# Flamingo layer: gated rotary cross-attention followed by a gated GELU feed-forward

A Trainium2 kernel in raw Bass, and a series of changes to it. Each change is traced through the code, then its result is given.

The kernel software-pipelines eight tiles through `run_steps`: in step k the engines handle the maxima of tile k + 1, the scores, Exp and weighting of tile k, and the finishing of tile k - 1. PE writes eight PSUM banks: two `exp_ps`, two `max_ps`, two `pv_ps`, `misc_a` and `misc_b`. VectorE reduces the maxima and divides, ScalarE runs Exp and evacuates banks, Pool does elementwise adds, subtracts and multiplies, and SP moves the split operands through DRAM. After the tiles, a feed-forward loop of eight iterations reuses `max_ps` and `exp_ps` for `gate_and_up` and the `pv_ps` and `misc` banks for `down`. Every cross-engine order is a semaphore count that is written by hand, such as `reduced`, `exp_done`, `gelu_ready` and `act_ready`.

## The inputs

The reference program's inputs, by name, type and shape:

~~~text
x: float32 [16, 64, 256]
ctx_2048: float32 [16, 64, 256]
g_xattn: float32 [1]
g_ffn: float32 [1]
L0_xattn_Wq: float32 [64, 64]
L0_xattn_bq: float32 [64]
L0_xattn_Wk: float32 [64, 64]
L0_xattn_bk: float32 [64]
L0_xattn_Wv: float32 [64, 64]
L0_xattn_bv: float32 [64]
L0_xattn_Wo: float32 [64, 64]
L0_xattn_bo: float32 [64]
L0_ffn_w_gating: float32 [2, 256, 1024]
L0_ffn_w_linear: float32 [1024, 256]
~~~

## The kernel

This version passes the check below. Parts that the changes do not touch are left out, as marked.

~~~python
from contextlib import ExitStack
import numpy as np
import concourse.bass as bass
from concourse import mybir
ALU = mybir.AluOpType
ACT = mybir.ActivationFunctionType
AX = mybir.AxisListType
F32 = mybir.dt.float32
BF16 = mybir.dt.bfloat16
I32 = mybir.dt.int32
I16 = mybir.dt.int16
B, CH, T = 16, 64, 256
H, D = 8, 8
HID = 1024
P = 128
TILES = B // 2
UNITS = 2 * H
KC = T // P
EPS = 1e-5
SCORE_SCALE = 1.0 / float(np.sqrt(np.float32(D)))
Q_TERMS = (0, 0, 0, 1, 1, 2)
K_TERMS = (0, 1, 2, 0, 1, 0)
TERMS = len(Q_TERMS)
MAX_ROW = 64
F_CH = HID // P
DIRECT_AT, OUT_AT, TURN_AT, ROTATED_AT, V_AT = 3, 7, 10, 11, 14
PAIRS = F_CH // 2
ROWS = TILES * P
HALF = ROWS // 2
HEAD_ORDER = (0, 2, 4, 6, 1, 3, 5, 7)
# ... lines 31 to 36 left out
def rope_tables():
    theta = (1.0 / np.float32(10000.0) ** (np.arange(0, D // 2, 2, dtype=np.float32) / np.float32(D // 2)))
    angle = np.arange(T, dtype=np.float32)[None, :] * theta.astype(np.float32)[:, None]
    cos, sin = np.ones((D, T), np.float32), np.zeros((D, T), np.float32)
    for d in range(D // 2):
        cos[d] = np.cos(angle[d % 2])
        sin[d] = np.sin(angle[d % 2]) * (-1.0 if d < 2 else 1.0)
    return np.tile(cos, (P // D, 1)), np.tile(sin, (P // D, 1))
def rope_partner():
    d = np.arange(CH) % D
    return np.arange(CH) - d + np.where(d < D // 2, (d + 2) % 4, d)
def flamingo_layer(nc, x, ctx, g_xattn, g_ffn, w_heads, b_heads, wo_bv, w_gating, w_linear, cos_sin, ident, ones, out):
# ... lines 49 to 51 left out
    parts_dram = nc.dram_tensor("parts_dram", (2, 2, P, TERMS, T), BF16, kind="Internal").ap()
    with ExitStack() as stack:
        def sb(name, shape, dt):
            return stack.enter_context(nc.sbuf_tensor(name, shape, dt))
        def sem(name):
            return stack.enter_context(nc.semaphore(name))
# ... lines 58 to 116 left out
        def bank(name):
            return stack.enter_context(nc.psum_tensor(name, [P, 512], F32))
        exp_ps = [bank(f"exp_ps{n}") for n in range(2)]
        max_ps = [bank(f"max_ps{n}") for n in range(2)]
        pv_ps = [bank(f"pv_ps{n}") for n in range(2)]
        misc_a = bank("misc_a")
        misc_b = bank("misc_b")
        ffn_ps = (max_ps, exp_ps)
        def scores_ps(i, u):
            return (exp_ps + max_ps)[u % 4] if is_step(i, TILES - 1) else exp_ps[u % 2]
        turned_max = [bank[0:2 * UNITS, 0:P // 2].bitcast(BF16) for bank in (misc_b, misc_a)]
        down_banks = (*pv_ps, misc_a, misc_b)
        def turned_rows(bank):
            return bank[:].bitcast(BF16).rearrange("p (c r) -> p c r", c=KC)
        x_early = sem("x_early")
        x_loaded = sem("x_loaded")
        w_loaded = sem("w_loaded")
        consts_loaded = sem("consts_loaded")
        g_loaded = sem("g_loaded")
# ... lines 136 to 181 left out
        xnb_ready = sem("xnb_ready")
        xt_done = sem("xt_done")
        xt_ready = sem("xt_ready")
        up_done = sem("up_done")
        gelu_ready = sem("gelu_ready")
        act_ready = sem("act_ready")
        sum_ready = sem("sum_ready")
        act8_ready = sem("act8_ready")
        last_act8_ready = sem("last_act8_ready")
        down_done = sem("down_done")
        ffnb_ready = sem("ffnb_ready")
        out_ready = sem("out_ready")
        out_stored = sem("out_stored")
        EARLY = 2
        W_DMAS = 5
        CONST_DMAS = 5
        PARTS_STORED = 6 * 16
        EXPANDED = 3 * 16
        NEWTON_STEPS = 3
        LN_STEPS = 6 + 4 * NEWTON_STEPS
        def wait(eng, s, count):
            if isinstance(count, int) and count <= 0:
                return
            eng.wait_ge(s, count)
        def cols(i, n):
            return bass.ds(i * n, n)
        def run_steps(eng, step):
            def one(k, known):
                step(k, known % 2, *(0 <= known + ahead < TILES for ahead in (3, 2, 1, 0, -1)))
            for k in range(-3, 1):
                one(k, k)
            with eng.Fori(1, TILES - 4, 2) as k:
                one(k, 1)
                one(k + 1, 2)
            for k in range(TILES - 3, TILES):
                one(k, k)
        def is_step(k, *steps):
            return isinstance(k, int) and k in steps
        def rsqrt_start(eng, s, count, moments, norm):
            value, half, y, _ = norm
            eng.tensor_scalar(value, moments, EPS, None, ALU.add).then_inc(s, 1)
            eng.tensor_scalar(half, moments, EPS, -0.5, ALU.add, ALU.mult).then_inc(s, 1)
            eng.wait_ge(s, count + 1)
            eng.tensor_scalar(y.bitcast(I32), value.bitcast(I32), 1, None, ALU.logical_shift_right).then_inc(s, 1)
            eng.wait_ge(s, count + 3)
            eng.tensor_scalar(y.bitcast(I32), y.bitcast(I32), -1.0, float(0x5F3759DF), ALU.mult, ALU.add).then_inc(s, 1)
        def rsqrt_newton(eng, s, count, norm):
            _, half, y, work = norm
            eng.wait_ge(s, count)
            if y.shape[1] == 1:
                eng.scalar_tensor_tensor(work, y, y, half, ALU.mult, ALU.mult).then_inc(s, 1)
                eng.wait_ge(s, count + 1)
            else:
                eng.tensor_tensor(work, y, y, ALU.mult).then_inc(s, 1)
                eng.wait_ge(s, count + 1)
                count += 1
                eng.tensor_tensor(work, work, half, ALU.mult).then_inc(s, 1)
                eng.wait_ge(s, count + 1)
            eng.scalar_tensor_tensor(y, work, 1.5, y, ALU.add, ALU.mult).then_inc(s, 1)
        def round_hidden(eng, m, ready):
            eng.wait_ge(sum_ready, m + 1)
            at = m % PAIRS * 2 * HALF
            eng.tensor_tensor(act8[m // PAIRS][:, at:at + 2 * HALF], act_sum[:, m % 2], act_pow[:, m % 2],
                              ALU.subtract).then_inc(ready, 1)
        def store(eng, s, b):
            eng.dma_start(out_tiles[s][:, 2 * b:2 * b + 2, :], x_sb[64 * s:64 * s + 64, 2 * b * T:(2 * b + 2) * T]
                          .rearrange("c (i t) -> c i t", t=T)).then_inc(out_stored, 16)
        block = stack.enter_context(nc.Block())
        @block.sync
        def _(sp):
            def load_tiles(dst, src, first, last, loaded):
                for s in range(2):
                    sp.dma_start(dst[64 * s:64 * s + 64, first * T:last * T].rearrange("c (i t) -> c i t", t=T),
                                 src[s][:, first:last, :]).then_inc(loaded, 16)
            load_tiles(x_sb, x_tiles, 0, EARLY, x_early)
            load_tiles(ctx_sb, ctx_tiles, 0, EARLY, ctx_early)
            sp.wait_ge(w_loaded, 16 * W_DMAS)
            load_tiles(x_sb, x_tiles, EARLY, TILES, x_loaded)
            load_tiles(ctx_sb, ctx_tiles, EARLY, TILES, ctx_loaded)
            sp.wait_ge(zeroed_v, 2)
            for g in range(4):
                sp.dma_start(w_out[32 * g:32 * g + 16, :], wo_bv[16 * g:16 * g + 16, :]).then_inc(consts_loaded, 16)
            sp.dma_start(ident_f[:], ident).then_inc(consts_loaded, 16)
            def fetch_ctx(i, p):
                wait(sp, v_done, i - 1)
                for s in range(2):
                    src = ctx_tiles[s][:, bass.ds(i, 1), :].rearrange("c i t -> c (i t)")
                    sp.dma_start(ctx_v[p][64 * s:64 * s + 64, :], src).then_inc(ctx_v_loaded[p], 16)
            def max_trip(i, p, s):
                sp.wait_ge(maxrow_ready, 2 * i + s + 1)
                sp.dma_start(q_exp[p][MAX_ROW:MAX_ROW + 2, s * H * T:(s + 1) * H * T],
                             max_rows[:, s]).then_inc(max_loaded[s], 16)
            def send_out(i, p):
                part_sems = (part0_ready, part1_ready, part2_ready)
                for part, (first, count) in enumerate(((0, 3), (3, 2), (5, 1))):
                    sp.wait_ge(part_sems[part], i + 1)
                    src = parts[:, part:part + 1, 0:T].broadcast_to((P, count, T))
                    sp.dma_start(parts_dram[p, 0][:, first:first + count, :], src).then_inc(parts_stored, 16)
                for first, count in ((0, 3), (3, 2), (5, 1)):
                    sp.dma_start(parts_dram[p, 1][:, first:first + count, :],
                                 parts[:, 0:count, T:2 * T]).then_inc(parts_stored, 16)
            def bring_in(i, p, s):
                wait(sp, scores_done, UNITS * (i - 2) + H * (s + 1))
                if is_step(i, 1):
                    sp.wait_ge(max_done, H * s + 1)
                side = slice(s * H * T, (s + 1) * H * T)
                sp.dma_start(q_exp[p][MAX_ROW:MAX_ROW + 2, side], zero_rows[:]).then_inc(expanded[s], 16)
                sp.wait_ge(parts_stored, PARTS_STORED * (i + 1))
                for n, dst in enumerate((q_exp[p], k_exp[p])):
                    src = parts_dram[p, n][64 * s:64 * s + 64].rearrange("(u d) a t -> (d a) u t", d=D)
                    sp.dma_start(dst[0:TERMS * D, side].rearrange("r (u t) -> r u t", t=T),
                                 src).then_inc(expanded[s], 16)
            def step(k, par, project, split, maxima, exps, finish):
                if maxima:
# ... lines 296 to 298 left out
                if split:
                    if is_step(k, -2):
                        sp.wait_ge(zeroed_v, 3)
                        sp.wait_ge(zeroed_p, 3)
                        for p in range(2):
                            sp.dma_start(k_exp[p][MAX_ROW:MAX_ROW + 2, :].bitcast(F32), ones).then_inc(ones_loaded, 16)
                    fetch_ctx(k + 2, par)
                    send_out(k + 2, par)
# ... lines 307 to 310 left out
            for b in range(TILES // 2):
                sp.wait_ge(out_ready, b + 1)
                for s in range(2 if b < 2 else 1):
                    store(sp, s, b)
            sp.wait_ge(out_stored, 16 * TILES)
        @block.gpsimd
        def _(pool):
            nc.gpsimd.memset(one_and_half[:], 1.5)
            nc.gpsimd.memset(zero_rows[:].bitcast(F32), 0.0).then_inc(zeroed_p, 1)
            nc.gpsimd.memset(q_exp[1][:].bitcast(F32), 0.0).then_inc(zeroed_p, 1)
            nc.gpsimd.memset(k_exp[1][:].bitcast(F32), 0.0).then_inc(zeroed_p, 1)
            def load_weights(n):
                if n < 2:
                    src = w_gating[n].rearrange("(c p) f -> p c f", p=P)
                    stage = w_stage[n][:].rearrange("p (c f) -> p c f", c=KC)
                else:
                    src = w_linear.rearrange("(f p) t -> p f t", p=P)
                    stage = w_stage[n][:].rearrange("p (f t) -> p f t", t=T)
                pool.dma_start(stage, src).then_inc(wts_loaded[n], 16)
            def half_of(t, c):
                return t[:, c * HID:(c + 1) * HID]
            def add_weights(n, c):
                pool.wait_ge(wts_pow, 2 * n + 2)
                wait(pool, wts_ready, 2 * n)
                nc.gpsimd.tensor_tensor(half_of(w_sum, c), half_of(w_stage[n], c), half_of(w_pow[n], c),
                                        ALU.add).then_inc(wts_sum, 1)
            def round_weights(n, c):
                pool.wait_ge(wts_sum, 2 * n + c + 1)
                nc.gpsimd.tensor_tensor(half_of((w_gate8, w_up8, w_down8)[n], c), half_of(w_sum, c),
                                        half_of(w_pow[n], c), ALU.subtract).then_inc(wts_ready, 1)
            def split_parts(i):
                pool.wait_ge(qk_ready, i + 1)
                pool.wait_ge(part0_ready, i + 1)
                wait(pool, part2_ready, i)
                wait(pool, part1_ready, i)
                nc.gpsimd.tensor_tensor(left1[:], qk[:], parts[:, 0, :], ALU.subtract).then_inc(left_ready, 1)
                pool.wait_ge(left_ready, i + 1)
                pool.wait_ge(part1_ready, i + 1)
                nc.gpsimd.tensor_tensor(parts[:, 2, :], left1[:], parts[:, 1, :],
                                        ALU.subtract).then_inc(part2_ready, 1)
            def of_both(t):
                return t.rearrange("p (n t) -> p n t", n=2)
            table = [rope_sb[:, n:n + 1, :].broadcast_to((P, 2, T)) for n in range(2)]
            def rotate_by_cos(i):
                pool.wait_ge(rope_done, 4 * i + 2)
                wait(pool, qk_ready, i)
                nc.gpsimd.tensor_tensor(of_both(by_cos[:]), of_both(rope_a[:]), table[0],
                                        ALU.mult).then_inc(cos_done, 1)
            def rotate_by_sin(i):
                pool.wait_ge(rope_done, 4 * i + 4)
                nc.gpsimd.tensor_tensor(of_both(by_sin[:]), of_both(rope_b[:]), table[1],
                                        ALU.mult).then_inc(sin_done, 1)
                wait(pool, left_ready, i)
                wait(pool, part0_ready, i)
                pool.wait_ge(cos_done, i + 1)
                pool.wait_ge(sin_done, i + 1)
                nc.gpsimd.tensor_tensor(qk[:], by_cos[:], by_sin[:], ALU.add).then_inc(qk_ready, 1)
# ... lines 368 to 380 left out
            def residual(i):
                pool.wait_ge(y_ready, i + 1)
                nc.gpsimd.tensor_tensor(x_sb[:, cols(i, T)], x_sb[:, cols(i, T)], attn_y[:],
                                        ALU.add).then_inc(x1_ready, 1)
            def round_second(i):
                pool.wait_ge(xn2_ready, 3 * i + 3)
                wait(pool, xnb_ready, i)
                nc.gpsimd.tensor_tensor(xn2_sum[:], xn2[:], xn2_pow[:], ALU.add).then_inc(xn2_summed, 1)
                pool.wait_ge(xn2_summed, i + 1)
                nc.gpsimd.tensor_tensor(xn_b[:, cols(i, T)], xn2_sum[:], xn2_pow[:],
                                        ALU.subtract).then_inc(xnb_ready, 1)
# ... lines 392 to 436 left out
        def _(act):
# ... lines 438 to 444 left out
            for n, g in enumerate((g_xattn, g_ffn)):
                act.dma_start(gates[:, n:n + 1], g.broadcast_to((P, 1))).then_inc(g_loaded, 16)
            act.wait_ge(g_loaded, 32)
            nc.scalar.activation(tanh_g[:], gates[:], ACT.Tanh).then_inc(gates_ready, 1)
            act.wait_ge(w_loaded, 16 * W_DMAS)
            def take_bias():
                act.wait_ge(gates_ready, 1)
                act.wait_ge(bias_done, 1)
                nc.scalar.activation(out_bias[:], misc_b[:, 0:1], ACT.Identity, bias=b_proj[:, 4:5]).then_inc(
                    gates_ready, 1)
                act.wait_ge(gates_ready, 2)
                nc.scalar.activation(gated_bo[:], out_bias[:], ACT.Copy, scale=tanh_g[:, 0:1]).then_inc(
                    gates_ready, 1)
            def take_rope(i, direct):
                src, dst = (misc_b, rope_a) if direct else (misc_a, rope_b)
                act.wait_ge(proj_done, 4 * i + (2 if direct else 4))
                wait(act, cos_done if direct else sin_done, i)
                for n in range(2):
                    b = 2 * n + (0 if direct else 1)
                    nc.scalar.activation(dst[:, n * T:(n + 1) * T], src[:, n * T:(n + 1) * T], ACT.Identity,
                                         bias=b_proj[:, b:b + 1]).then_inc(rope_done, 1)
            def take_v(i, p):
                act.wait_ge(v_done, i + 1)
                wait(act, pv_done, 4 * (i - 1))
                dst = v_ext[p][:].rearrange("p (m b) r -> p m b r", b=2)
                src = misc_b[:, 0:2 * P].rearrange("p (m b d) -> p m b d", b=2, d=D)
                for hl in range(2):
                    nc.scalar.copy(dst[:, :, hl, hl * D:(hl + 1) * D], src[:, :, hl, :]).then_inc(v_ready, 1)
            def take_part0(i):
                act.wait_ge(qk_ready, i + 1)
                wait(act, parts_stored, PARTS_STORED * i)
                wait(act, part2_ready, i)
                nc.scalar.copy(parts[:, 0, :], qk[:]).then_inc(part0_ready, 1)
            def take_part1(i):
                act.wait_ge(left_ready, i + 1)
                nc.scalar.copy(parts[:, 1, :], left1[:]).then_inc(part1_ready, 1)
            def take_y(i):
                act.wait_ge(wo_done, i + 1)
                wait(act, x1_ready, i)
                if is_step(i, 0):
                    act.wait_ge(gates_ready, 3)
                nc.scalar.activation(attn_y[:], misc_a[:, 0:T], ACT.Identity, bias=gated_bo[:],
                                     scale=tanh_g[:, 0:1]).then_inc(y_ready, 1)
            def take_max(i, s):
                act.wait_ge(maxt_done, 2 * i + s + 1)
                wait(act, max_loaded[s], 16 * i)
                nc.scalar.copy(max_rows[:, s], turned_max[s]).then_inc(maxrow_ready, 1)
            def take_turned(n, bank, first, count):
                act.wait_ge(xt_done, n + 1)
                at = slice(first % 4 * P, (first % 4 + count) * P)
                nc.scalar.copy(xn_t[:, first // 4, :, at], turned_rows(bank)[:, :, at]).then_inc(xt_ready, 1)
            def step(k, par, project, split, maxima, exps, finish):
                for u in range(UNITS):
                    if exps:
                        act.wait_ge(scores_done, UNITS * k + u + 1)
                        wait(act, pv_done, 4 * k + u // 4 - 1)
                        nc.scalar.activation(probs[:, u % 8, :], scores_ps(k, u)[:], ACT.Exp,
                                             scale=SCORE_SCALE).then_inc(exp_done, 1)
                    if u == 0 and exps:
                        take_v(k, par)
                    if u == 2 and exps:
                        take_max(k, 1)
                    if u == 1 and split:
# ... lines 508 to 522 left out
            run_steps(act, step)
            def gelu(j, slot, chunk):
                act.wait_ge(up_done, j + 1)
                at = slice(chunk * HALF, (chunk + 1) * HALF)
                nc.scalar.activation(gelu_b[:, slot, at], ffn_ps[chunk][0][:], ACT.Gelu_apprx_tanh).then_inc(
                    gelu_ready, 1)
                nc.scalar.copy(up_b[:, slot, at], ffn_ps[chunk][1][:]).then_inc(gelu_ready, 1)
            def take_down(b):
                act.wait_ge(down_done, b + 1)
                nc.scalar.copy(ffn_b[:, cols(b, 2 * T)], down_banks[b][:]).then_inc(ffnb_ready, 1)
            for m in range(2 * PAIRS):
                wait(act, act_ready, 3 * (m - 2) + 1)
                for chunk in range(2):
                    gelu(2 * m + chunk, m % 2, chunk)
                    if m == 0 and chunk == 1:
                        take_y(TILES - 1)
                if m == 1:
                    take_turned(1, misc_b, TILES // 2, TILES // 2 - 1)
                if m == PAIRS - 1:
                    take_turned(2, misc_a, TILES - 1, 1)
                if m == PAIRS + 2:
                    take_down(0)
                    take_down(1)
            for b in (2, 3):
                take_down(b)
            for b in (2, 3):
                act.wait_ge(out_ready, b + 1)
                store(act, 1, b)
        @block.vector
        def _(dve):
            nc.vector.memset(w_proj[:], 0.0).then_inc(zeroed_v, 1)
            nc.vector.memset(w_out[:], 0.0).then_inc(zeroed_v, 1)
            def first_norm(first, count, base):
                tiles = range(first, first + count)
                for i in tiles:
# ... lines 558 to 569 left out
                for i in tiles:
                    nc.vector.tensor_scalar(xn_sb[:, i * T:(i + 1) * T], x_sb[:, i * T:(i + 1) * T],
                                            moments[:, i, 0:1], norm1[2][:, i:i + 1], ALU.subtract,
                                            ALU.mult).then_inc(xn_ready, 1)
                return base
            dve.wait_ge(x_early, 32)
            first_steps = first_norm(0, 1, 0)
            nc.vector.memset(q_exp[0][:].bitcast(F32), 0.0)
            nc.vector.memset(k_exp[0][:].bitcast(F32), 0.0).then_inc(zeroed_v, 1)
            first_steps = first_norm(1, 1, first_steps)
            dve.wait_ge(x_loaded, 32)
# ... lines 581 to 590 left out
            def max_high(i, s):
                dve.wait_ge(reduced, UNITS * i + H * (s + 1))
                wait(dve, maxt_done, 2 * (i - 1) + s + 1)
                nc.vector.tensor_scalar(max_parts[:, s, 0, :], max_cols[:, s, :], -1.0, None,
                                        ALU.mult).then_inc(maxpart_ready, 1)
            def max_low(i, s):
                dve.wait_ge(maxpart_ready, 4 * i + 2 * s + 1)
                nc.vector.scalar_tensor_tensor(max_parts[:, s, 1, :], max_cols[:, s, :], -1.0, max_parts[:, s, 0, :],
                                               ALU.mult, ALU.subtract).then_inc(maxpart_ready, 1)
            blocks = o_t[:].rearrange("p s t -> p (s t)").rearrange("p (n r) -> p n r", r=32)
            def divide(i, p, part):
                if part == 0:
                    dve.wait_ge(pv_done, 4 * (i + 1))
                    nc.vector.transpose(o_t[:].rearrange("p s t -> p (s t)"), pv_ps[p][:]).then_inc(ot_ready, 1)
                if part == 1:
                    dve.wait_ge(ot_ready, i + 1)
                    nc.vector.reciprocal(inv_sum[:], blocks[:, :, 16:18]).then_inc(inv_ready, 1)
                if part == 2:
                    dve.wait_ge(inv_ready, i + 1)
                    heads = blocks[:, :, 0:16].rearrange("p n (b d) -> p n b d", b=2)
                    inv = inv_sum[:].rearrange("p n (b o) -> p n b o", o=1).broadcast_to((P, 2 * T // 32, 2, D))
                    nc.vector.tensor_tensor(heads, heads, inv, ALU.mult).then_inc(scaled, 1)
                if part == 3:
                    dve.wait_ge(scaled, i + 1)
                    wait(dve, wo_done, i)
                    nc.vector.transpose(o_norm[:].rearrange("p s t -> p (s t)"),
                                        o_t[:].rearrange("p s t -> p (s t)")).then_inc(onorm_ready, 1)
            def second_stats(i):
                dve.wait_ge(x1_ready, i + 1)
                nc.vector.bn_stats(stats2[:], x_sb[:, cols(i, T)]).then_inc(ln2, 1)
            def second_moments(i):
                dve.wait_ge(ln2, LN_STEPS * i + 1)
                nc.vector.memset(norm2[3][:], 0.0)
                nc.vector.bn_aggr(moments2[:], stats2[:]).then_inc(ln2, 1)
            def second_guess(i):
                dve.wait_ge(ln2, LN_STEPS * i + 2)
                rsqrt_start(dve, ln2, LN_STEPS * i + 2, moments2[:, 1:2], [n[:] for n in norm2])
            def second_apply(i, steps=LN_STEPS):
                dve.wait_ge(ln2, LN_STEPS * i + steps)
                wait(dve, xnb_ready, i)
                nc.vector.tensor_scalar(xn2[:], x_sb[:, cols(i, T)], moments2[:, 0:1], norm2[2][:], ALU.subtract,
                                        ALU.mult).then_inc(xn2_ready, 1)
            def second_powers(i, part):
                dve.wait_ge(xn2_ready, 3 * i + 1 + part)
                if part == 0:
                    nc.vector.tensor_scalar(xn2_pow[:].bitcast(I32), xn2[:].bitcast(I32), F32_EXPONENT, None,
                                            ALU.bitwise_and).then_inc(xn2_ready, 1)
                else:
                    nc.vector.tensor_scalar(xn2_pow[:], xn2_pow[:], E4M3_MAGIC, E4M3_MAGIC * E4M3_MIN_NORMAL,
                                            ALU.mult, ALU.max).then_inc(xn2_ready, 1)
            def weight_powers(n):
                power = w_pow[n][:]
                dve.wait_ge(wts_loaded[n], 16)
                nc.vector.tensor_scalar(power.bitcast(I32), w_stage[n][:].bitcast(I32), F32_EXPONENT, None,
                                        ALU.bitwise_and).then_inc(wts_pow, 1)
                dve.wait_ge(wts_pow, 2 * n + 1)
                nc.vector.tensor_scalar(power, power, E4M3_MAGIC, E4M3_MAGIC * E4M3_MIN_NORMAL, ALU.mult,
                                        ALU.max).then_inc(wts_pow, 1)
            def step(k, par, project, split, maxima, exps, finish):
                for u in range(UNITS):
                    if maxima:
                        i = k + 1
                        s, h = u // H, u % H
                        dve.wait_ge(max_done, UNITS * i + u + 1)
                        if h == 0:
                            wait(dve, maxpart_ready, 4 * (i - 1) + 2 * s + 2)
                        nc.vector.tensor_reduce(max_cols[:, s, 2 * h:2 * h + 2],
                                                max_ps[u % 2][:].rearrange("p (c t) -> p c t", c=KC),
                                                AX.X, ALU.max).then_inc(reduced, 1)
                    if u == 0 and exps:
                        max_low(k, 1)
                    if u == 0 and is_step(k, TILES - 1):
                        weight_powers(2)
                    if u in (2, 3, 4, 5) and finish:
# ... lines 665 to 683 left out
                if is_step(k, -2):
                    weight_powers(0)
                    weight_powers(1)
            run_steps(dve, step)
            for part in range(4):
                divide(TILES - 1, 1, part)
            def hidden_sum(m):
                dve.wait_ge(act_ready, 3 * m + 3)
                nc.vector.tensor_tensor(act_sum[:, m % 2], act_b[:, m % 2], act_pow[:, m % 2], ALU.add).then_inc(
                    sum_ready, 1)
            def hidden(m):
                product, power = act_b[:, m % 2], act_pow[:, m % 2]
                dve.wait_ge(gelu_ready, 4 * m + 4)
                nc.vector.tensor_tensor(product, gelu_b[:, m % 2], up_b[:, m % 2], ALU.mult).then_inc(act_ready, 1)
                dve.wait_ge(act_ready, 3 * m + 1)
                wait(dve, act8_ready, m - 1)
                nc.vector.tensor_scalar(power.bitcast(I16), product.bitcast(I16), BF16_EXPONENT, None,
                                        ALU.bitwise_and).then_inc(act_ready, 1)
                dve.wait_ge(act_ready, 3 * m + 2)
                nc.vector.tensor_scalar(power, power, E4M3_MAGIC_BF16, E4M3_MAGIC_BF16 * E4M3_MIN_NORMAL, ALU.mult,
                                        ALU.max).then_inc(act_ready, 1)
            def output(b):
                dve.wait_ge(ffnb_ready, b + 1)
                nc.vector.scalar_tensor_tensor(x_sb[:, cols(b, 2 * T)], ffn_b[:, cols(b, 2 * T)], tanh_g[:, 1:2],
                                               x_sb[:, cols(b, 2 * T)], ALU.mult, ALU.add).then_inc(out_ready, 1)
            for m in range(2 * PAIRS):
                hidden(m)
                if m < 2 * PAIRS - 1:
                    hidden_sum(m)
                if m == 0:
                    last = TILES - 1
                    second_stats(last)
                    second_moments(last)
                    second_guess(last)
                    for n in range(NEWTON_STEPS):
                        rsqrt_newton(dve, ln2, LN_STEPS * last + 6 + 2 * n, [n[:] for n in norm2])
                    second_apply(last, 6 + 2 * NEWTON_STEPS)
                    second_powers(last, 0)
                    second_powers(last, 1)
                if m in (PAIRS + 2, PAIRS + 3):
                    output(m - PAIRS - 2)
            hidden_sum(2 * PAIRS - 1)
            round_hidden(dve, 2 * PAIRS - 1, last_act8_ready)
            output(2)
            output(3)
        @block.tensor
        def _(pe):
            pe.wait_ge(w_loaded, 16 * W_DMAS)
            def project_bias():
                pe.wait_ge(consts_loaded, 16 * CONST_DMAS)
                pe.wait_ge(v_ready, 2)
                for s in range(2):
                    mm = nc.tensor.matmul(misc_b[64 * s:64 * s + 64, 0:1], w_o, bv_sb, start=True, stop=True)
                mm.then_inc(bias_done, 1)
            def project_part(i, direct, of_k):
                dst, n = (misc_b, 0) if direct else (misc_a, 1)
                if of_k:
                    pe.wait_ge(ctx_early if is_step(i, *range(EARLY)) else ctx_loaded, 32)
                    nc.tensor.matmul(dst[:, T:2 * T], w_proj[:, (2 + n) * P:(3 + n) * P], ctx_sb[:, cols(i, T)],
                                     start=True, stop=True).then_inc(proj_done, 1)
                else:
                    pe.wait_ge(xn_ready, i + 1)
                    nc.tensor.matmul(dst[:, 0:T], w_proj[:, n * P:(n + 1) * P], xn_sb[:, cols(i, T)], start=True,
                                     stop=True).then_inc(proj_done, 1)
            def project_v(i, p):
                pe.wait_ge(ctx_v_loaded[p], 16 * (i - p) + 32)
                for c in range(KC):
                    mm = nc.tensor.matmul(misc_b[:, c * P:(c + 1) * P], ctx_v[p][:, c * P:(c + 1) * P],
                                          w_proj[:, 4 * P:5 * P],
                                          start=True, stop=True)
                mm.then_inc(v_done, 1)
            def maximum_scores(i, p, u):
                wait(pe, reduced, UNITS * i + u - 1)
                for c in range(KC):
                    mm = nc.tensor.matmul(max_ps[u % 2][:, c * T:(c + 1) * T],
                                          q_exp[p][:, u * T + c * P:u * T + (c + 1) * P],
                                          k_exp[p][:, u * T:(u + 1) * T], start=True, stop=True)
                mm.then_inc(max_done, 1)
            def scores(i, p, u):
                if is_step(i, TILES - 1) and u >= 2:
                    if u < 4:
                        pe.wait_ge(reduced, UNITS * TILES)
                    else:
                        pe.wait_ge(exp_done, UNITS * i + u - 3)
                else:
                    wait(pe, exp_done, UNITS * i + u - 1)
                at = (u // H * H + HEAD_ORDER[u % H]) * T
                for c in range(KC):
                    mm = nc.tensor.matmul(scores_ps(i, u)[:, c * T:(c + 1) * T],
                                          k_exp[p][:, at + c * P:at + (c + 1) * P],
                                          q_exp[p][:, at:at + T], start=True, stop=True)
                mm.then_inc(scores_done, 1)
            def weigh(i, p, n):
                s, hl = n // 2, n % 2
                pe.wait_ge(exp_done, UNITS * i + 4 * n + 4)
                if n == 0:
                    pe.wait_ge(v_ready, 2 * (i + 1))
                    wait(pe, ot_ready, i - 1)
                for c in range(KC):
                    for g in range(4):
                        mm = nc.tensor.matmul(pv_ps[p][32 * g:32 * g + 32, s * T:(s + 1) * T],
                                              v_ext[p][:, (c * 2 + s) * H + 2 * g + hl, :],
                                              probs[:, (4 * n + g) % 8, c * T:(c + 1) * T],
                                              start=(hl == 0 and c == 0), stop=(hl == 1 and c == KC - 1))
                mm.then_inc(pv_done, 1)
            def turn_maxima(i, s):
                if is_step(i, 0) and s == 0:
                    pe.wait_ge(zeroed_v, 10)
                pe.wait_ge(maxpart_ready, 4 * i + 2 * s + 2)
                nc.tensor.transpose(turned_max[s], max_parts[:, s].rearrange("p j u -> p (j u)"),
                                    ident_b[:]).then_inc(maxt_done, 1)
            def out_projection(i):
                pe.wait_ge(onorm_ready, i + 1)
                for s in range(2):
                    mm = nc.tensor.matmul(misc_a[64 * s:64 * s + 64, 0:T], w_o, o_norm[:, s, :], start=True,
                                          stop=True)
                mm.then_inc(wo_done, 1)
            def turn_rows(bank, first, count):
                pe.wait_ge(xnb_ready, first + count)
                for c in range(KC):
                    for i in range(first, first + count):
                        mm = nc.tensor.transpose(turned_rows(bank)[:, c, i % 4 * P:(i % 4 + 1) * P],
                                                 xn_b[:, i * T + c * P:i * T + (c + 1) * P], ident_b[:])
                mm.then_inc(xt_done, 1)
            def step(k, par, project, split, maxima, exps, finish):
                def capped(i, by):
                    return by * (min(i, TILES - 1) + 1) if isinstance(i, int) else by * (i + 1)
# ... lines 811 to 856 left out
                        pe.wait_ge(v_ready, 2 * TILES)
                        turn_rows(misc_b, 0, 4)
                    if u in (5, 9, 13) and exps:
                        weigh(k, par, (u - 5) // 4)
            run_steps(pe, step)
            def gate_and_up(j, f, half, slot):
                wait(pe, gelu_ready, 2 * (j - 1))
                for w, dst in zip((w_gate8, w_up8), ffn_ps[slot]):
                    for c in range(KC):
                        mm = nc.tensor.matmul(dst[:], w[:, bass.ds(f * P + c * HID, P)], xn_t[:, half, c, :],
                                              start=(c == 0), stop=(c == KC - 1))
                mm.then_inc(up_done, 1)
            def down(at, bank):
                for f in range(F_CH):
                    mm = nc.tensor.matmul(bank[:, 0:T], act8[:, bass.ds(at + f * HALF, P)],
                                          w_down8[:, f * T:(f + 1) * T], start=(f == 0), stop=(f == F_CH - 1))
                mm.then_inc(down_done, 1)
            weigh(TILES - 1, 1, 3)
            def gate_and_up(j, f, half, slot):
                wait(pe, gelu_ready, 2 * (j - 1))
                for w, dst in zip((w_gate8, w_up8), ffn_ps[slot]):
                    for c in range(KC):
                        mm = nc.tensor.matmul(dst[:], w[:, bass.ds(f * P + c * HID, P)], xn_t[:, half, c, :],
                                              start=(c == 0), stop=(c == KC - 1))
                mm.then_inc(up_done, 1)
            def down(m):
                half, first = m // PAIRS, 2 * (m % PAIRS)
                if m < 2 * PAIRS - 1:
                    pe.wait_ge(act8_ready, m + 1)
                else:
                    pe.wait_ge(last_act8_ready, 1)
                for n in range(TILES // 2):
                    for f in (first, first + 1):
                        at = f * HALF + n * P
                        mm = nc.tensor.matmul(down_banks[half * 2 + n // 2][:, n % 2 * T:(n % 2 + 1) * T],
                                              act8[half][:, at:at + P],
                                              w_down8[:, f * T:(f + 1) * T], start=(f == 0 and n % 2 == 0),
                                              stop=(f == F_CH - 1 and n % 2 == 1))
                    if first + 2 == F_CH and n % 2 == 1:
                        mm.then_inc(down_done, 1)
            pe.wait_ge(wts_ready, 4)
            pe.wait_ge(xt_ready, 1)
            for m in range(2 * PAIRS):
                for n in range(2):
                    gate_and_up(2 * m + n, 2 * (m % PAIRS) + n, m // PAIRS, n)
                    if m == 0 and n == 1:
                        pe.wait_ge(maxrow_ready, 2 * TILES)
                        out_projection(TILES - 1)
                if m == 2:
                    pe.wait_ge(wts_ready, 6)
                    pe.wait_ge(ot_ready, TILES)
                if m == PAIRS - 1:
                    pe.wait_ge(y_ready, TILES)
                    turn_rows(misc_a, TILES - 1, 1)
                if m > 2:
                    down(m - 3)
                if m == 1:
                    turn_rows(misc_b, TILES // 2, TILES // 2 - 1)
                if m == PAIRS - 1:
                    pe.wait_ge(xt_ready, 3)
            down(2 * PAIRS - 3)
            down(2 * PAIRS - 2)
            down(2 * PAIRS - 1)
def kernel(x, ctx_2048, g_xattn, g_ffn, L0_xattn_Wq, L0_xattn_bq, L0_xattn_Wk, L0_xattn_bk, L0_xattn_Wv, L0_xattn_bv,
           L0_xattn_Wo, L0_xattn_bo, L0_ffn_w_gating, L0_ffn_w_linear):
    import concourse.bacc as bacc
    from concourse.bass_utils import run_bass_kernel_spmd
    partner = rope_partner()
    cos, sin = rope_tables()
    def column(b):
        return np.asarray(b).reshape(CH, 1)
    def turned(w):
        return np.asarray(w).T
    heads = (L0_xattn_Wq, np.asarray(L0_xattn_Wq)[partner], L0_xattn_Wk, np.asarray(L0_xattn_Wk)[partner], L0_xattn_Wv)
    biases = (L0_xattn_bq, np.asarray(L0_xattn_bq)[partner], L0_xattn_bk, np.asarray(L0_xattn_bk)[partner], L0_xattn_bo)
    ins = {
        "x": x, "ctx": ctx_2048, "g_xattn": np.asarray(g_xattn).reshape(1, 1), "g_ffn": np.asarray(g_ffn).reshape(1, 1),
        "w_heads": np.stack([turned(w) for w in heads], axis=1),
        "b_heads": np.concatenate([column(b) for b in biases], axis=1),
        "wo_bv": np.concatenate([turned(L0_xattn_Wo), column(L0_xattn_bv)], axis=1),
        "w_gating": L0_ffn_w_gating, "w_linear": L0_ffn_w_linear,
        "cos_sin": np.stack([cos, sin], axis=1), "ident": np.eye(P, dtype=np.float32),
        "ones": np.full((2, UNITS * T // 2), TWO_BF16_ONES, dtype=np.float32),
    }
    nc = bacc.Bacc("TRN2", target_bir_lowering=False, num_devices=1)
    arrays = {f"in_{name}": np.ascontiguousarray(a) for name, a in ins.items()}
    args = [nc.dram_tensor(name, a.shape, mybir.dt.from_np(a.dtype), kind="ExternalInput").ap()
            for name, a in arrays.items()]
    out = nc.dram_tensor("out", (B, CH, T), F32, kind="ExternalOutput").ap()
    flamingo_layer(nc, *args, out)
    return run_bass_kernel_spmd(nc, [arrays], core_ids=[0]).results[0]["out"]
~~~

## The check

Each version is built for the chip and then run in the instruction-level simulator with its race detector on. The run must end, and the outputs must be finite and agree with the reference within bounds. A version can fail by a data race (a PSUM bank conflict among them), a semaphore race, a deadlock, NaN or inf, wrong values, a read of memory that it has not written, or a refusal by the build. The simulator fills memory that was never written with NaN and refuses most reads of bytes that still belong to an earlier tile.

## Change 1, to the kernel above

~~~diff
--- before.py
+++ after.py
@@ -123,7 +123,9 @@
         misc_b = bank("misc_b")
         ffn_ps = (max_ps, exp_ps)
         def scores_ps(i, u):
-            return (exp_ps + max_ps)[u % 4] if is_step(i, TILES - 1) else exp_ps[u % 2]
+            return (max_ps + exp_ps)[u % 4] if is_step(i, TILES - 1) else exp_ps[u % 2]
+        def maxima_ps(i, u):
+            return (max_ps + exp_ps)[u % 4] if is_step(i, 0) else max_ps[u % 2]
         turned_max = [bank[0:2 * UNITS, 0:P // 2].bitcast(BF16) for bank in (misc_b, misc_a)]
         down_banks = (*pv_ps, misc_a, misc_b)
         def turned_rows(bank):
@@ -272,14 +274,20 @@
                 sp.dma_start(q_exp[p][MAX_ROW:MAX_ROW + 2, s * H * T:(s + 1) * H * T],
                              max_rows[:, s]).then_inc(max_loaded[s], 16)
             def send_out(i, p):
-                part_sems = (part0_ready, part1_ready, part2_ready)
-                for part, (first, count) in enumerate(((0, 3), (3, 2), (5, 1))):
-                    sp.wait_ge(part_sems[part], i + 1)
-                    src = parts[:, part:part + 1, 0:T].broadcast_to((P, count, T))
-                    sp.dma_start(parts_dram[p, 0][:, first:first + count, :], src).then_inc(parts_stored, 16)
-                for first, count in ((0, 3), (3, 2), (5, 1)):
-                    sp.dma_start(parts_dram[p, 1][:, first:first + count, :],
-                                 parts[:, 0:count, T:2 * T]).then_inc(parts_stored, 16)
+                def store_terms(of_k, first, count, part, part_count):
+                    src = parts[:, part:part + part_count, of_k * T:(of_k + 1) * T]
+                    if part_count < count:
+                        src = src.broadcast_to((P, count, T))
+                    sp.dma_start(parts_dram[p, of_k][:, first:first + count, :], src).then_inc(parts_stored, 16)
+                sp.wait_ge(part0_ready, i + 1)
+                store_terms(0, 0, 3, 0, 1)
+                store_terms(1, 5, 1, 0, 1)
+                sp.wait_ge(part1_ready, i + 1)
+                store_terms(0, 3, 2, 1, 1)
+                store_terms(1, 3, 2, 0, 2)
+                sp.wait_ge(part2_ready, i + 1)
+                store_terms(0, 5, 1, 2, 1)
+                store_terms(1, 0, 3, 0, 3)
             def bring_in(i, p, s):
                 wait(sp, scores_done, UNITS * (i - 2) + H * (s + 1))
                 if is_step(i, 1):
@@ -540,7 +548,7 @@
                     take_turned(1, misc_b, TILES // 2, TILES // 2 - 1)
                 if m == PAIRS - 1:
                     take_turned(2, misc_a, TILES - 1, 1)
-                if m == PAIRS + 2:
+                if m == PAIRS + 1:
                     take_down(0)
                     take_down(1)
             for b in (2, 3):
@@ -753,18 +761,20 @@
                                           start=True, stop=True)
                 mm.then_inc(v_done, 1)
             def maximum_scores(i, p, u):
-                wait(pe, reduced, UNITS * i + u - 1)
+                wait(pe, reduced, UNITS * i + u - (3 if is_step(i, 0) else 1))
                 for c in range(KC):
-                    mm = nc.tensor.matmul(max_ps[u % 2][:, c * T:(c + 1) * T],
+                    mm = nc.tensor.matmul(maxima_ps(i, u)[:, c * T:(c + 1) * T],
                                           q_exp[p][:, u * T + c * P:u * T + (c + 1) * P],
                                           k_exp[p][:, u * T:(u + 1) * T], start=True, stop=True)
                 mm.then_inc(max_done, 1)
             def scores(i, p, u):
-                if is_step(i, TILES - 1) and u >= 2:
-                    if u < 4:
+                if is_step(i, TILES - 1):
+                    if u < 2:
                         pe.wait_ge(reduced, UNITS * TILES)
                     else:
                         pe.wait_ge(exp_done, UNITS * i + u - 3)
+                elif is_step(i, 0) and u < 2:
+                    pe.wait_ge(reduced, UNITS)
                 else:
                     wait(pe, exp_done, UNITS * i + u - 1)
                 at = (u // H * H + HEAD_ORDER[u % H]) * T
@@ -860,23 +870,13 @@
                         weigh(k, par, (u - 5) // 4)
             run_steps(pe, step)
             def gate_and_up(j, f, half, slot):
-                wait(pe, gelu_ready, 2 * (j - 1))
+                if j < 2:
+                    pe.wait_ge(exp_done, UNITS * TILES - 2 * (1 - j))
+                else:
+                    pe.wait_ge(gelu_ready, 2 * (j - 1))
                 for w, dst in zip((w_gate8, w_up8), ffn_ps[slot]):
                     for c in range(KC):
-                        mm = nc.tensor.matmul(dst[:], w[:, bass.ds(f * P + c * HID, P)], xn_t[:, half, c, :],
-                                              start=(c == 0), stop=(c == KC - 1))
-                mm.then_inc(up_done, 1)
-            def down(at, bank):
-                for f in range(F_CH):
-                    mm = nc.tensor.matmul(bank[:, 0:T], act8[:, bass.ds(at + f * HALF, P)],
-                                          w_down8[:, f * T:(f + 1) * T], start=(f == 0), stop=(f == F_CH - 1))
-                mm.then_inc(down_done, 1)
-            weigh(TILES - 1, 1, 3)
-            def gate_and_up(j, f, half, slot):
-                wait(pe, gelu_ready, 2 * (j - 1))
-                for w, dst in zip((w_gate8, w_up8), ffn_ps[slot]):
-                    for c in range(KC):
-                        mm = nc.tensor.matmul(dst[:], w[:, bass.ds(f * P + c * HID, P)], xn_t[:, half, c, :],
+                        mm = nc.tensor.matmul(dst[:], w[:, c * HID + f * P:c * HID + (f + 1) * P], xn_t[:, half, c, :],
                                               start=(c == 0), stop=(c == KC - 1))
                 mm.then_inc(up_done, 1)
             def down(m):
@@ -899,6 +899,8 @@
             for m in range(2 * PAIRS):
                 for n in range(2):
                     gate_and_up(2 * m + n, 2 * (m % PAIRS) + n, m // PAIRS, n)
+                    if m == 0 and n == 0:
+                        weigh(TILES - 1, 1, 3)
                     if m == 0 and n == 1:
                         pe.wait_ge(maxrow_ready, 2 * TILES)
                         out_projection(TILES - 1)
~~~

The change reorders the banks in `scores_ps`, gives tile 0's `maximum_scores` four banks through `maxima_ps`, regroups the stores in `send_out`, takes the first down results earlier, and moves the last `weigh` behind the first `gate_and_up`. Two things are to be checked: whether `gate_and_up`'s `exp_done` waits cover the last reads of `ffn_ps`, and whether tile 0's `tensor_reduce` reads the bank that `maximum_scores` wrote.

`ffn_ps = (max_ps, exp_ps)`, so `gate_and_up` writes `max_ps` for j = 0 and `exp_ps` for j = 1. In tile 7 `(max_ps + exp_ps)[u % 4]` puts u = 12 and 13 in `max_ps`, u = 14 and 15 in `exp_ps`. The waits are `exp_done` at 126, the Exp of u = 13, and at 128, the Exp of u = 15. `scores` has already waited for `reduced` at 128. The first place holds.

In tile 0 `maxima_ps` sends u = 2 to `exp_ps[0]` and u = 4 back to `max_ps[0]`. The `tensor_reduce` still reads `max_ps[u % 2]`, so for u = 2 it reads `max_ps[0]` once `max_done` is 3. `maximum_scores` for u = 4 waits for `reduced` at 4 - 3 = 1, which is the reduce of u = 0 alone.

Nothing orders PE's write for u = 4 against VectorE's read for u = 2. The Trainium skill's page "PSUM — Partial Sum Buffer" makes that pair a bank collision. The reduce also takes u = 0's scores for u = 2, but values are compared only after the run.

Verdict: it fails with a data race.

Result: the version failed with a data race.

~~~text
PsumBankConflict: PSUM bank conflict (core 0): PE WRITE(max_ps0) and the earlier DVE READ(max_ps0) both use PSUM bank 2, partitions 0-31, and nothing orders them: the earlier instruction is DVE instruction #75 and engine PE is only synchronized with DVE instructions through #73. Two engines may not access one 2048-byte PSUM bank within the same 32-partition quadrant at the same time, reads included and whether or not their bytes overlap (here partitions 0-127 on DVE and 0-127 on PE): the bank is one single-ported RAM per partition and the hardware does not arbitrate. On trn2 the NEFF runs to completion and NRT reports TRAINIUM_NC_ERROR_TYPE_PSUM_COLLISION (NRT_EXEC_COMPLETED_WITH_ERR, code 1004), a colliding read can return corrupted data and a colliding Activation or DVE write is mostly dropped; measured for every pairing of a PE write, an Activation read or write and a DVE read or write in one block, clean across quadrants and across banks. Order the two with a semaphore wait, or put them on different banks. (neuron-cc's scheduler fences such pairs, in a pass concourse does not run; Tile serializes the accesses to each PSUM bank.)
[cut]
~~~

## Change 2, to the kernel above

~~~diff
--- before.py
+++ after.py
@@ -123,7 +123,9 @@
         misc_b = bank("misc_b")
         ffn_ps = (max_ps, exp_ps)
         def scores_ps(i, u):
-            return (exp_ps + max_ps)[u % 4] if is_step(i, TILES - 1) else exp_ps[u % 2]
+            return (max_ps + exp_ps)[u % 4] if is_step(i, TILES - 1) else exp_ps[u % 2]
+        def maxima_ps(i, u):
+            return (max_ps + exp_ps)[u % 4] if is_step(i, 0) else max_ps[u % 2]
         turned_max = [bank[0:2 * UNITS, 0:P // 2].bitcast(BF16) for bank in (misc_b, misc_a)]
         down_banks = (*pv_ps, misc_a, misc_b)
         def turned_rows(bank):
@@ -272,14 +274,20 @@
                 sp.dma_start(q_exp[p][MAX_ROW:MAX_ROW + 2, s * H * T:(s + 1) * H * T],
                              max_rows[:, s]).then_inc(max_loaded[s], 16)
             def send_out(i, p):
-                part_sems = (part0_ready, part1_ready, part2_ready)
-                for part, (first, count) in enumerate(((0, 3), (3, 2), (5, 1))):
-                    sp.wait_ge(part_sems[part], i + 1)
-                    src = parts[:, part:part + 1, 0:T].broadcast_to((P, count, T))
-                    sp.dma_start(parts_dram[p, 0][:, first:first + count, :], src).then_inc(parts_stored, 16)
-                for first, count in ((0, 3), (3, 2), (5, 1)):
-                    sp.dma_start(parts_dram[p, 1][:, first:first + count, :],
-                                 parts[:, 0:count, T:2 * T]).then_inc(parts_stored, 16)
+                def store_terms(of_k, first, count, part, part_count):
+                    src = parts[:, part:part + part_count, of_k * T:(of_k + 1) * T]
+                    if part_count < count:
+                        src = src.broadcast_to((P, count, T))
+                    sp.dma_start(parts_dram[p, of_k][:, first:first + count, :], src).then_inc(parts_stored, 16)
+                sp.wait_ge(part0_ready, i + 1)
+                store_terms(0, 0, 3, 0, 1)
+                store_terms(1, 5, 1, 0, 1)
+                sp.wait_ge(part1_ready, i + 1)
+                store_terms(0, 3, 2, 1, 1)
+                store_terms(1, 3, 2, 0, 2)
+                sp.wait_ge(part2_ready, i + 1)
+                store_terms(0, 5, 1, 2, 1)
+                store_terms(1, 0, 3, 0, 3)
             def bring_in(i, p, s):
                 wait(sp, scores_done, UNITS * (i - 2) + H * (s + 1))
                 if is_step(i, 1):
@@ -655,7 +663,7 @@
                         if h == 0:
                             wait(dve, maxpart_ready, 4 * (i - 1) + 2 * s + 2)
                         nc.vector.tensor_reduce(max_cols[:, s, 2 * h:2 * h + 2],
-                                                max_ps[u % 2][:].rearrange("p (c t) -> p c t", c=KC),
+                                                maxima_ps(i, u)[:].rearrange("p (c t) -> p c t", c=KC),
                                                 AX.X, ALU.max).then_inc(reduced, 1)
                     if u == 0 and exps:
                         max_low(k, 1)
@@ -760,17 +768,10 @@
                                           k_exp[p][:, u * T:(u + 1) * T], start=True, stop=True)
                 mm.then_inc(max_done, 1)
             def scores(i, p, u):
-                if is_step(i, TILES - 1) and u >= 2:
-                    if u < 4:
-                        pe.wait_ge(reduced, UNITS * TILES)
-                    else:
-                        pe.wait_ge(exp_done, UNITS * i + u - 3)
-                else:
-                    wait(pe, exp_done, UNITS * i + u - 1)
+                wait(pe, exp_done, UNITS * i + u - 1)
                 at = (u // H * H + HEAD_ORDER[u % H]) * T
                 for c in range(KC):
-                    mm = nc.tensor.matmul(scores_ps(i, u)[:, c * T:(c + 1) * T],
-                                          k_exp[p][:, at + c * P:at + (c + 1) * P],
+                    mm = nc.tensor.matmul(exp_ps[u % 2][:, c * T:(c + 1) * T], k_exp[p][:, at + c * P:at + (c + 1) * P],
                                           q_exp[p][:, at:at + T], start=True, stop=True)
                 mm.then_inc(scores_done, 1)
             def weigh(i, p, n):
@@ -899,7 +900,7 @@
             for m in range(2 * PAIRS):
                 for n in range(2):
                     gate_and_up(2 * m + n, 2 * (m % PAIRS) + n, m // PAIRS, n)
-                    if m == 0 and n == 1:
+                    if m == 0 and n == 0:
                         pe.wait_ge(maxrow_ready, 2 * TILES)
                         out_projection(TILES - 1)
                 if m == 2:
~~~

The change reorders `scores_ps`, adds `maxima_ps` for the `tensor_reduce`, has `scores` always write `exp_ps[u % 2]`, regroups the stores in `send_out`, and issues the last `out_projection` one `gate_and_up` earlier. Two things are to be checked: whether the last tile's Exp reads the bank that `scores` wrote, and whether tile 0's `tensor_reduce` reads the bank that `maximum_scores` wrote.

For tile 7 the Exp reads `(max_ps + exp_ps)[u % 4]`: `max_ps[0]` at u = 0 and `max_ps[1]` at u = 1. `scores` writes `exp_ps[0]` and `exp_ps[1]` for those two. The banks agree only where u % 4 is 2 or 3. This is a fault, but it lies in step 7, the last of `run_steps`.

Tile 0's maxima belong to step -1. `maximum_scores` writes `max_ps[u % 2]`, while the `tensor_reduce` reads `maxima_ps(i, u)`, which at u = 2 is `exp_ps[0]`. It waits only for `max_done` at 3.

That bank is filled by `scores`, whose flag `exps` is first true in step 0. PE cannot be there yet: `maximum_scores` for u = 4 waits for `reduced` at 3, the count that this same reduce supplies. The Trainium skill's page "TensorE: Matmul & The Clock Gate" has matmuls start and complete in program order. The reduce of u = 2 therefore reads a bank that holds no scores, eight steps before the Exp fault is met.

Verdict: it reads memory that it has not written, or goes out of bounds.

Result: the version read memory that it had not written, or went out of bounds.

~~~text
RuntimeError: Attempt to read data for psum tensor exp_ps0 (id: 1) accessed memory that's uninitialized
~~~

## Change 3, to the kernel above

~~~diff
--- before.py
+++ after.py
@@ -531,16 +531,16 @@
                 act.wait_ge(down_done, b + 1)
                 nc.scalar.copy(ffn_b[:, cols(b, 2 * T)], down_banks[b][:]).then_inc(ffnb_ready, 1)
             for m in range(2 * PAIRS):
-                wait(act, act_ready, 3 * (m - 2) + 1)
+                wait(act, act_ready, 4 * (m - 2) + 1)
                 for chunk in range(2):
                     gelu(2 * m + chunk, m % 2, chunk)
-                    if m == 0 and chunk == 1:
+                    if m == 0 and chunk == 0:
                         take_y(TILES - 1)
                 if m == 1:
                     take_turned(1, misc_b, TILES // 2, TILES // 2 - 1)
                 if m == PAIRS - 1:
                     take_turned(2, misc_a, TILES - 1, 1)
-                if m == PAIRS + 2:
+                if m == PAIRS + 1:
                     take_down(0)
                     take_down(1)
             for b in (2, 3):
~~~

The change raises the ScalarE loop's `act_ready` threshold to `4 * (m - 2) + 1`, runs the last `take_y` after the first `gelu`, and takes the first two down results one iteration earlier. Two things are to be checked: whether `hidden`, adding three to `act_ready` per `m`, reaches each threshold without needing the `gelu` it holds back, and whether `down(3)` can finish while ScalarE waits in `take_down(0)`.

`hidden` adds 3 to `act_ready` per m, and count 3 * m + 1 is the product that reads the `gelu_b` and `up_b` slot. The new thresholds for m = 2 to 7 are 1, 5, 9, 13, 17, 21; the slots are read at 1, 4, 7, 10, 13, 16, so none is overwritten early. Counts 13, 17 and 21 come from `hidden(4)`, `hidden(5)` and `hidden(6)`, which wait for `gelu_ready` at 20, 24 and 28. ScalarE supplies those in m = 4, 5 and 6, each before the wait, and `hidden(6)` precedes `output(0)`. No circle forms.

ScalarE enters `take_down(0)` in m = 5 with 24 `gelu_ready` counts given. PE's m = 6 needs 22 and 24 for its two `gate_and_up` calls. `down(3)` then needs `act8_ready` at 4, the rounding of data that `hidden(3)` makes from `gelu_ready` 16. It adds both `down_done` counts.

`take_y` waits for `wo_done` at 8. PE reaches `out_projection(TILES - 1)` behind `gate_and_up` thresholds of -2 and 0, which `wait` skips, so the second `gelu` is not needed.

Verdict: it passes the check.

Result: the version passed the check.

## Change 4, on top of change 3

~~~diff
--- before.py
+++ after.py
@@ -122,10 +122,10 @@
         misc_a = bank("misc_a")
         misc_b = bank("misc_b")
         ffn_ps = (max_ps, exp_ps)
-        def scores_ps(i, u):
-            return (exp_ps + max_ps)[u % 4] if is_step(i, TILES - 1) else exp_ps[u % 2]
         turned_max = [bank[0:2 * UNITS, 0:P // 2].bitcast(BF16) for bank in (misc_b, misc_a)]
         down_banks = (*pv_ps, misc_a, misc_b)
+        def pair(buffer, slot):
+            return buffer[:, slot]
         def turned_rows(bank):
             return bank[:].bitcast(BF16).rearrange("p (c r) -> p c r", c=KC)
         x_early = sem("x_early")
@@ -185,7 +185,6 @@
         up_done = sem("up_done")
         gelu_ready = sem("gelu_ready")
         act_ready = sem("act_ready")
-        sum_ready = sem("sum_ready")
         act8_ready = sem("act8_ready")
         last_act8_ready = sem("last_act8_ready")
         down_done = sem("down_done")
@@ -239,7 +238,7 @@
                 eng.wait_ge(s, count + 1)
             eng.scalar_tensor_tensor(y, work, 1.5, y, ALU.add, ALU.mult).then_inc(s, 1)
         def round_hidden(eng, m, ready):
-            eng.wait_ge(sum_ready, m + 1)
+            eng.wait_ge(act_ready, 4 * m + 4)
             at = m % PAIRS * 2 * HALF
             eng.tensor_tensor(act8[m // PAIRS][:, at:at + 2 * HALF], act_sum[:, m % 2], act_pow[:, m % 2],
                               ALU.subtract).then_inc(ready, 1)
@@ -498,7 +497,7 @@
                     if exps:
                         act.wait_ge(scores_done, UNITS * k + u + 1)
                         wait(act, pv_done, 4 * k + u // 4 - 1)
-                        nc.scalar.activation(probs[:, u % 8, :], scores_ps(k, u)[:], ACT.Exp,
+                        nc.scalar.activation(probs[:, u % 8, :], exp_ps[u % 2][:], ACT.Exp,
                                              scale=SCORE_SCALE).then_inc(exp_done, 1)
                     if u == 0 and exps:
                         take_v(k, par)
@@ -687,29 +686,25 @@
             run_steps(dve, step)
             for part in range(4):
                 divide(TILES - 1, 1, part)
-            def hidden_sum(m):
-                dve.wait_ge(act_ready, 3 * m + 3)
-                nc.vector.tensor_tensor(act_sum[:, m % 2], act_b[:, m % 2], act_pow[:, m % 2], ALU.add).then_inc(
-                    sum_ready, 1)
-            def hidden(m):
-                product, power = act_b[:, m % 2], act_pow[:, m % 2]
+            def hidden(m, slot):
+                product, power = pair(act_b, slot), pair(act_pow, slot)
                 dve.wait_ge(gelu_ready, 4 * m + 4)
-                nc.vector.tensor_tensor(product, gelu_b[:, m % 2], up_b[:, m % 2], ALU.mult).then_inc(act_ready, 1)
-                dve.wait_ge(act_ready, 3 * m + 1)
+                nc.vector.tensor_tensor(product, pair(gelu_b, slot), pair(up_b, slot), ALU.mult).then_inc(act_ready, 1)
+                dve.wait_ge(act_ready, 4 * m + 1)
                 wait(dve, act8_ready, m - 1)
                 nc.vector.tensor_scalar(power.bitcast(I16), product.bitcast(I16), BF16_EXPONENT, None,
                                         ALU.bitwise_and).then_inc(act_ready, 1)
-                dve.wait_ge(act_ready, 3 * m + 2)
+                dve.wait_ge(act_ready, 4 * m + 2)
                 nc.vector.tensor_scalar(power, power, E4M3_MAGIC_BF16, E4M3_MAGIC_BF16 * E4M3_MIN_NORMAL, ALU.mult,
                                         ALU.max).then_inc(act_ready, 1)
+                dve.wait_ge(act_ready, 4 * m + 3)
+                nc.vector.tensor_tensor(pair(act_sum, slot), product, power, ALU.add).then_inc(act_ready, 1)
             def output(b):
                 dve.wait_ge(ffnb_ready, b + 1)
                 nc.vector.scalar_tensor_tensor(x_sb[:, cols(b, 2 * T)], ffn_b[:, cols(b, 2 * T)], tanh_g[:, 1:2],
                                                x_sb[:, cols(b, 2 * T)], ALU.mult, ALU.add).then_inc(out_ready, 1)
             for m in range(2 * PAIRS):
-                hidden(m)
-                if m < 2 * PAIRS - 1:
-                    hidden_sum(m)
+                hidden(m, m % 2)
                 if m == 0:
                     last = TILES - 1
                     second_stats(last)
@@ -720,9 +715,8 @@
                     second_apply(last, 6 + 2 * NEWTON_STEPS)
                     second_powers(last, 0)
                     second_powers(last, 1)
-                if m in (PAIRS + 2, PAIRS + 3):
-                    output(m - PAIRS - 2)
-            hidden_sum(2 * PAIRS - 1)
+                if m in (PAIRS + 1, PAIRS + 2):
+                    output(m - PAIRS - 1)
             round_hidden(dve, 2 * PAIRS - 1, last_act8_ready)
             output(2)
             output(3)
@@ -760,17 +754,10 @@
                                           k_exp[p][:, u * T:(u + 1) * T], start=True, stop=True)
                 mm.then_inc(max_done, 1)
             def scores(i, p, u):
-                if is_step(i, TILES - 1) and u >= 2:
-                    if u < 4:
-                        pe.wait_ge(reduced, UNITS * TILES)
-                    else:
-                        pe.wait_ge(exp_done, UNITS * i + u - 3)
-                else:
-                    wait(pe, exp_done, UNITS * i + u - 1)
+                wait(pe, exp_done, UNITS * i + u - 1)
                 at = (u // H * H + HEAD_ORDER[u % H]) * T
                 for c in range(KC):
-                    mm = nc.tensor.matmul(scores_ps(i, u)[:, c * T:(c + 1) * T],
-                                          k_exp[p][:, at + c * P:at + (c + 1) * P],
+                    mm = nc.tensor.matmul(exp_ps[u % 2][:, c * T:(c + 1) * T], k_exp[p][:, at + c * P:at + (c + 1) * P],
                                           q_exp[p][:, at:at + T], start=True, stop=True)
                 mm.then_inc(scores_done, 1)
             def weigh(i, p, n):
@@ -899,7 +886,7 @@
             for m in range(2 * PAIRS):
                 for n in range(2):
                     gate_and_up(2 * m + n, 2 * (m % PAIRS) + n, m // PAIRS, n)
-                    if m == 0 and n == 1:
+                    if m == 0 and n == 0:
                         pe.wait_ge(maxrow_ready, 2 * TILES)
                         out_projection(TILES - 1)
                 if m == 2:
@@ -908,13 +895,12 @@
                 if m == PAIRS - 1:
                     pe.wait_ge(y_ready, TILES)
                     turn_rows(misc_a, TILES - 1, 1)
-                if m > 2:
-                    down(m - 3)
+                if m > 1:
+                    down(m - 2)
                 if m == 1:
                     turn_rows(misc_b, TILES // 2, TILES // 2 - 1)
                 if m == PAIRS - 1:
                     pe.wait_ge(xt_ready, 3)
-            down(2 * PAIRS - 3)
             down(2 * PAIRS - 2)
             down(2 * PAIRS - 1)
 def kernel(x, ctx_2048, g_xattn, g_ffn, L0_xattn_Wq, L0_xattn_bq, L0_xattn_Wk, L0_xattn_bk, L0_xattn_Wv, L0_xattn_bv,
~~~

The change folds `hidden_sum` into `hidden` with four `act_ready` increments, drops `sum_ready`, keeps all scores in `exp_ps`, and issues `down`, `output` and the last `out_projection` earlier. Two things are to be checked: whether every `act_ready` threshold matches four increments per `m`, and whether `gate_and_up` first writes `max_ps` only after its last `tensor_reduce`, without the `reduced` wait in `scores`.

`hidden` increments `act_ready` four times per m and waits at `4 * m + 1`, `4 * m + 2` and `4 * m + 3` in between. `round_hidden` waits at `4 * m + 4`, the sum; for m = 7 that is 32, all of 8 * 4. ScalarE's `4 * (m - 2) + 1` is the product of `hidden(m - 2)`, the read of the slot that `gelu` reuses. All thresholds match.

The first `gate_and_up` has threshold -2, which `wait` skips. Ahead of it `weigh(TILES - 1, 1, 3)` waits for `exp_done` at 128. On ScalarE, a strict FIFO, tile 7's Exps from u = 3 follow `take_max(k, 1)`, which waits for `maxt_done` at 16. `turn_maxima` gives that count after `maxpart_ready` at 32, which `max_low` gives after `max_high` waited for `reduced` at 128. Every reduce precedes the write.

`down(0)` stands behind `ot_ready` at 8, so `pv_ps` is free. `output(0)` needs `take_down(0)`, hence `down(3)`, which PE issues in m = 5 behind `gelu_ready` 18 and 20. Neither needs VectorE past `hidden(4)`.

Verdict: it passes the check.

Result: the version passed the check.

## Change 5, to the kernel above

~~~diff
--- before.py
+++ after.py
@@ -498,7 +498,7 @@
                     if exps:
                         act.wait_ge(scores_done, UNITS * k + u + 1)
                         wait(act, pv_done, 4 * k + u // 4 - 1)
-                        nc.scalar.activation(probs[:, u % 8, :], scores_ps(k, u)[:], ACT.Exp,
+                        nc.scalar.activation(probs[:, u % 8, :], exp_ps[u % 2][:], ACT.Exp,
                                              scale=SCORE_SCALE).then_inc(exp_done, 1)
                     if u == 0 and exps:
                         take_v(k, par)
~~~

The change makes the Exp activation read `exp_ps[u % 2]` for every tile, where it read the bank that `scores_ps(k, u)` returns. Two things are to be checked: whether the last tile's Exp reads, for every `u`, the bank that `scores` wrote, and whether the `exp_done` waits in `scores` keep its writes off an `exp_ps` bank that an Exp is still reading.

For tile 7 `scores` writes `scores_ps(i, u)`, which is `(exp_ps + max_ps)[u % 4]`: u = 0 to 4 go to `exp_ps[0]`, `exp_ps[1]`, `max_ps[0]`, `max_ps[1]` and `exp_ps[0]`. The Exp of u = 2 reads `exp_ps[2 % 2]`, `exp_ps[0]`, where the scores of u = 0 were put. The two agree for tiles 0 to 6, but in tile 7 only where u % 4 is 0 or 1.

For u = 4 `scores` waits for `exp_done` at `UNITS * i + u - 3` = 112 + 4 - 3 = 113, the Exp of u = 0. The Exp of u = 2 is the 115th. That Exp waits for `scores_done` at 115, the scores of u = 2, while those of u = 4 are the 117th.

Once the Exp of u = 0 is done, PE may write `exp_ps[0]` for u = 4 while ScalarE reads the same bank for u = 2, and neither wait covers the other. The wrong scores for u = 2 are a second fault, but they show only in the outputs, after this unordered access has been met.

Verdict: it fails with a data race.

Result: the version failed with a data race.

~~~text
PsumBankConflict: PSUM bank conflict (core 0): Activation READ(exp_ps0) and the earlier PE WRITE(exp_ps0) both use PSUM bank 0, partitions 0-31, and nothing orders them: the earlier instruction is PE instruction #800 and engine Activation is only synchronized with PE instructions through #787. Two engines may not access one 2048-byte PSUM bank within the same 32-partition quadrant at the same time, reads included and whether or not their bytes overlap (here partitions 0-127 on PE and 0-127 on Activation): the bank is one single-ported RAM per partition and the hardware does not arbitrate. On trn2 the NEFF runs to completion and NRT reports TRAINIUM_NC_ERROR_TYPE_PSUM_COLLISION (NRT_EXEC_COMPLETED_WITH_ERR, code 1004), a colliding read can return corrupted data and a colliding Activation or DVE write is mostly dropped; measured for every pairing of a PE write, an Activation read or write and a DVE read or write in one block, clean across quadrants and across banks. Order the two with a semaphore wait, or put them on different banks. (neuron-cc's scheduler fences such pairs, in a pass concourse does not run; Tile serializes the accesses to each PSUM bank.)
[cut]
~~~

## Change 6, on top of change 4

~~~diff
--- before.py
+++ after.py
@@ -530,16 +530,16 @@
                 act.wait_ge(down_done, b + 1)
                 nc.scalar.copy(ffn_b[:, cols(b, 2 * T)], down_banks[b][:]).then_inc(ffnb_ready, 1)
             for m in range(2 * PAIRS):
-                wait(act, act_ready, 4 * (m - 2) + 1)
+                wait(act, act_ready, 3 * (m - 2) + 1)
                 for chunk in range(2):
                     gelu(2 * m + chunk, m % 2, chunk)
-                    if m == 0 and chunk == 0:
+                    if m == 0 and chunk == 1:
                         take_y(TILES - 1)
                 if m == 1:
                     take_turned(1, misc_b, TILES // 2, TILES // 2 - 1)
                 if m == PAIRS - 1:
                     take_turned(2, misc_a, TILES - 1, 1)
-                if m == PAIRS + 1:
+                if m == PAIRS + 2:
                     take_down(0)
                     take_down(1)
             for b in (2, 3):
~~~

The change lowers the ScalarE loop's `act_ready` threshold to `3 * (m - 2) + 1`, moves the last `take_y` behind the second `gelu`, and takes the first two down results one iteration later. Two things are to be checked: whether `gelu` overwrites a slot of `gelu_b` and `up_b` only after `hidden(m - 2)` has read it, and whether `take_down(0)` is reached while VectorE waits in `output(0)`.

In the version it starts from, `hidden` adds 4 to `act_ready` per m, and count 4 * m + 1 is the product that reads slot m % 2 of `gelu_b` and `up_b`. For m = 2 the threshold 1 is that product. For m = 3 it is 3 * 1 + 1 = 4, the sum of `hidden(0)`, while slot 1 is read by the product of `hidden(1)`, count 5. VectorE runs `second_stats(last)` to `second_powers(last, 1)` between the two.

`gelu(6, 1, 0)` also waits for `up_done` at 7. `gate_and_up` for j = 6 waits for `gelu_ready` at 10, and `down(0)` ahead of it for `act8_ready` at 1, the rounding behind `act_ready` 4. None of these covers count 5, so ScalarE can overwrite slot 1 of `gelu_b` under VectorE's read.

`take_down(0)` in m = 6 follows `gelu` calls that need `act_ready` at 13 and `up_done` at 13 and 14. PE gives those after `gelu_ready` 22 and 24, with `down(3)` already issued in m = 5. None needs VectorE past `output(0)`, so that place holds.

Verdict: it fails with a data race.

Result: the version failed with a data race.

~~~text
RaceCondition: Single-core race (core 0)
WRITE(ctx_sb) without proper synchronization with prior op READ(ctx_sb) which is DVE instruction #357, but this WRITE is only synchronized with DVE instructions through #340.
Prior Instruction I-2129 : DVE TensorTensor wait:S[gelu_ready]>=8 out=[dt.bfloat16@act_b_set+1024:[[2048, 128], [1, 1024]]] in=[dt.bfloat16@ctx_sb_set+1024:[[4096, 128], [1, 1024]], dt.bfloat16@ctx_sb_set+3072:[[4096, 128], [1, 1024]]] op=AluOpType.mult  update:S[act_ready]++1
Current Instruction I-1343 : ACT Activation wait:S[up_done]>=7 out=[dt.bfloat16@ctx_sb_set+1024:[[4096, 128], [1, 512]]] in=[dt.float32@max_ps0_set:[[512, 128], [1, 512]], 0, 1, 0] func=ActivationFunctionType.Gelu_apprx_tanh  update:S[gelu_ready]++1
~~~
